# A change to a kernel

A Trainium2 kernel in Tile for eight cores. Each change is traced through the code before it is run; then its result is given, and at the end why.

## The inputs

From the reference program:

~~~python
kernel_name = 'mk_seq_postln_d2_jaxref_r8_db498f'
~~~

The reference program's inputs, by name, type and shape, before any split over the cores:

~~~text
L0_attn_x: bfloat16 [1, 1024, 256]
L0_attn_Wqkv: bfloat16 [256, 768]
L0_attn_bqkv: bfloat16 [768]
L0_attn_Wo: bfloat16 [256, 256]
L0_attn_bo: bfloat16 [256]
L0_ffn_w_gate: bfloat16 [256, 1024]
L0_ffn_w_up: bfloat16 [256, 1024]
L0_ffn_w_down: bfloat16 [1024, 256]
L1_attn_in_proj_w: bfloat16 [1024, 256]
L1_attn_conv_w: bfloat16 [512, 4]
L1_attn_conv_b: bfloat16 [512]
L1_attn_x_proj_w: bfloat16 [48, 512]
L1_attn_dt_proj_w: bfloat16 [512, 16]
L1_attn_dt_proj_b: bfloat16 [512]
L1_attn_A_log: bfloat16 [512, 16]
L1_attn_D: bfloat16 [512]
L1_attn_out_proj_w: bfloat16 [256, 512]
L1_ffn_gate_w: bfloat16 [16, 256]
L1_ffn_w_gate_up: bfloat16 [16, 256, 352]
L1_ffn_w_down: bfloat16 [16, 176, 256]
L1_ffn_shared_gate_up: bfloat16 [256, 704]
L1_ffn_shared_down: bfloat16 [352, 256]
~~~

## The kernel

This version passes the check below. Parts that the changes do not touch are left out, as marked.

~~~python
import numpy as np
import concourse.bass as bass
from concourse import mybir
AF = mybir.ActivationFunctionType
ALU = mybir.AluOpType
BF = mybir.dt.bfloat16
F16 = mybir.dt.float16
F32 = mybir.dt.float32
I32 = mybir.dt.int32
GROUPS = [list(range(8))]
EPS = 1e-5
STEPS = [[0], [1], [2], [3], [4, 5], [6, 7]]
def input_shard_spec():
    return {"L1_attn_A_log": (("core_a", "core_b", "hbm"), None)}
def _tables():
    import ml_dtypes
    bf = ml_dtypes.bfloat16
    p = np.arange(128)
    mk = np.zeros((8, 128, 128), np.float32)
    for r in range(8):
        k = np.maximum(0, -((-(p - r)) // 8))
        for q in range(4):
# ... lines 23 to 27 left out
    ident = np.eye(128, dtype=np.float32)
    sel = np.zeros((128, 8, 8, 16), np.float32)
# ... lines 30 to 34 left out
    for base in (0, 32):
        for n in range(16):
            selbc[base + n, :, n] = 1.0
    sely = np.zeros((128, 4, 32), np.float32)
# ... lines 39 to 42 left out
    big = np.concatenate(
        [ident, mr.reshape(128, 32), sel.reshape(128, 1024), selbc.reshape(128, 128)], axis=1
    )
    return mk.astype(bf), big.astype(bf), np.concatenate([ident, sely.reshape(128, 128)], 1).astype(np.float32)
def hi_view(ap2d):
    return ap2d.bitcast(BF).rearrange("p (n two) -> p n two", two=2)[:, :, 1]
def kernel(tc, ins, outs):
    nc = tc.nc
    V, S, G, T = nc.vector, nc.scalar, nc.gpsimd, nc.tensor
# ... lines 52 to 59 left out
    ) as pp:
        def ps(shape=(128, 512), dt=F32):
            return pp.tile(list(shape), dt, name="ps", tag="ps")
        def pacc(shape=(128, 4, 128), dt=F32):
            return pp.tile(list(shape), dt, name="pacc", tag="pacc", bufs=3)
        def sb(shape, dt, name):
            return wp.tile(list(shape), dt, name=name)
        acm = tc.sbuf_pool(name="attn", bufs=1)
        ap_ = acm.__enter__()
        def sa(shape, dt, name):
            return ap_.tile(list(shape), dt, name=name)
# ... lines 71 to 73 left out
        big = sb([128, 128 + 32 + 1024 + 128], BF, "big")
# ... lines 75 to 111 left out
        wd = sb([128, 2, 4, 256], BF, "wd")
        dma(out=wd[:], in_=ins["L0_ffn_w_down"].rearrange("(f p j) m -> p f j m", f=2, j=4))
        dma(out=big[:, 160:1312], in_=big_d[:, 160:1312])
        win = sb([128, 8, 256], BF, "win")
# ... lines 116 to 121 left out
        wout = sb([128, 2, 512], BF, "wout")
        dma(out=wout[:], in_=ins["L1_attn_out_proj_w"].rearrange("(k p) d -> p k d", p=128))
        xpw = sb([48, 512], BF, "xpw")
# ... lines 125 to 127 left out
        egu = sb([128, 2, 16, 352], BF, "egu")
        def load_egu(k):
            dma(out=egu[:, k], in_=ins["L1_ffn_w_gate_up"].rearrange("e (k p) n -> k p e n", p=128)[k])
        dtw = sb([128, 4, 16], BF, "dtw")
# ... lines 132 to 134 left out
        dtT = sb([81, 4, 128], BF, "dtT")
# ... lines 136 to 140 left out
        cwb = sb([128, 4, 4], BF, "cwb")
        cbb = sb([128, 2, 4], BF, "cbb")
# ... lines 143 to 151 left out
        alog = sb([128, 8], BF, "alog")
        dma(out=alog[:], in_=ins["L1_attn_A_log"].rearrange("(g j) n -> (j n) g", g=8))
        edn = sb([128, 22, 256], BF, "edn")
        dma(out=edn[:], in_=ins["L1_ffn_w_down"].rearrange("e i m -> (e i) m").rearrange("(k p) m -> p k m", p=128))
        gw = sb([16, 256], BF, "gw")
        dma(out=gw[:], in_=ins["L1_ffn_gate_w"][:, :])
        sdn = sb([128, 3, 256], BF, "sdn")
        dma(out=sdn[:, 0:2, :], in_=ins["L1_ffn_shared_down"][0:256].rearrange("(k p) n -> p k n", p=128))
        dma(out=sdn[0:96, 2, :], in_=ins["L1_ffn_shared_down"][256:352])
        ident = big[:, 0:128]
        mr = big[:, 128:160]
        sel = big[:, 160:1184].rearrange("p (g m) -> p g m", g=8)
        selbc = big[:, 1184:1312]
        identf = idf[:, 0:128]
        sely = idf[:, 128:256].rearrange("p (g m) -> p g m", g=4)
        ident16 = sb([128, 128], F16, "ident16")
        V.tensor_copy(ident16[:], ident)
        ones = sb([128, 512], BF, "ones")
# ... lines 170 to 174 left out
        mhalf = sb([128, 1], F32, "mhalf")
        G.memset(mhalf[:], -0.5)
        def layernorm(y, name):
            st = rp.tile([128, 6], F32, name=name + "st", tag="lnst")
            mv = rp.tile([128, 2], F32, name=name + "mv", tag="lnmv")
            ve = rp.tile([128, 1], F32, name=name + "ve", tag="lnve")
            rs = rp.tile([128, 1], F32, name=name + "rs", tag="lnrs")
            V.bn_stats(st[:], y)
            V.bn_aggr(mv[:], st[:])
            V.tensor_scalar(ve[:], mv[:, 1:2], EPS, None, ALU.add)
            G.tensor_tensor(rs[:], ve[:], mhalf[:], ALU.pow)
            return mv, rs
        def transpose_split(xn, dst_hi, dst_lo, pst):
            for k in range(2):
                T.transpose(pst[:, k, :], xn[:, 128 * k : 128 * k + 128], identf)
            S.activation(dst_hi, pst[:], AF.Copy)
            V.tensor_tensor(dst_lo, pst[:], dst_hi, ALU.subtract)
        PE_ONLY = {mybir.EngineType.PE}
# ... lines 193 to 201 left out
        vv = sa([128, 8, 16, 32], BF, "vv")
        def warm(n):
            p = ps()
            for _ in range(n):
                for q in range(4):
                    T.matmul(p[32 * q : 32 * q + 32, :], ones[:, 0:32], ones[:], start=True, stop=True)
        def keep(t_, start=False):
            for q in range(4):
                T.matmul(
                    t_[32 * q : 32 * q + 32, :], zq[:], ones[:], start=start, stop=True, skip_group_check=True
                )
        def xtrans(h):
            pt = pacc((128, 2, 4, 128), BF)
            for b in range(4):
                for k in range(2):
                    T.transpose(pt[:, k, b, :], xall[:, 4 * h + b, 128 * k : 128 * k + 128], ident)
            for k in range(2):
                (V.tensor_copy if k == 0 else S.copy)(
                    xT[:, k, 512 * h : 512 * h + 512], pt[:, k].rearrange("p b s -> p (b s)")
                )
        def qtrans():
            pt = pacc((128, 2, 128), BF)
            for k in range(2):
                T.transpose(pt[:, k, :], xown[:, 128 * k : 128 * k + 128], ident)
            V.tensor_copy(xoT[:], pt[:])
        def qproj():
            pq = pacc((128, 2, 2, 128))
            for c in range(2):
# ... lines 230 to 238 left out
            V.tensor_tensor(ql[:], pq[:], qh[:], ALU.subtract)
        def kproj(c, h):
            p = ps()
            for k in range(2):
# ... lines 243 to 253 left out
            )
        def vproj(b2):
            p = ps((128, 2, 256))
            for b in range(2):
                kb = 2 * b2 + b
                for k in range(2):
                    T.matmul(
                        p[:, b, :], xT[:, k, 128 * kb : 128 * kb + 128], wqkv[:, k, 512:768], start=(k == 0), stop=(k == 1)
                    )
            dst = vv[:, 2 * b2 : 2 * b2 + 2]
            pv = p[:].rearrange("p b (h d) -> p b h d", d=16)
            S.copy(dst[:, :, :, 0:16], pv)
            V.tensor_tensor(dst[:, :, :, 16:32], pv, dst[:, :, :, 0:16], ALU.subtract)
        def scores(step):
            banks = [ps() for _ in range(4)]
            off = 0
            for kb in step:
                tt = 128 - 16 * kb
                ks = slice(128 * kb, 128 * kb + 128)
                qs = slice(16 * kb, 128)
                def dst(g, c):
                    return banks[g][:, off + 2 * c * tt : off + 2 * (c + 1) * tt].rearrange("p (e t) -> p e t", e=2)
                for c in range(2):
# ... lines 277 to 295 left out
        def softnum(step, banks, n0):
            pe = ap_.tile([128, 2048], F32, name="pe", tag="pe", bufs=3)
            pb = pe[:].bitcast(BF).rearrange("p (n two) -> p n two", two=2)
            for g in range(4):
                off = 0
                for kb in step:
                    tt = 128 - 16 * kb
                    def cut(t):
                        return t[:, 4 * off : 4 * off + 16 * tt].rearrange("p (q g t) -> p q g t", q=4, g=4)[:, :, g, :]
                    S.activation(
# ... lines 306 to 313 left out
            return (pb,)
        def weighted(step, pb, po, pl):
            off = 0
            for kb in step:
# ... lines 318 to 340 left out
        rec = sb([128, 128, 4], F32, "rec")
        oT = sb([128, 4, 128], F32, "oT")
        osum = sb([128, 4, 128], F32, "osum")
        oTl = sb([128, 512], BF, "oTl")
        def acc_tiles():
            po = [pacc() for _ in range(2)]
            pl = pacc()
            return [
                t_[:].rearrange("p a x -> p (a x)").rearrange("p (g t two) -> p g t two", g=2, two=2) for t_ in po
            ], pl[:].rearrange("p a x -> p (a x)").rearrange("p (t g) -> p t g", g=4)
        def finish_cols(pl, kb):
            ts = slice(16 * kb, 16 * kb + 16)
            V.reciprocal(rec[:, ts], pl[:, ts])
# ... lines 354 to 369 left out
        with tc.manual_schedule(engines=PE_ONLY):
            warm(4)
            xtrans(0)
            qtrans()
# ... lines 374 to 422 left out
        mv, rs = layernorm(py[:], "ln1")
        x1 = sb([128, 256], F32, "x1")
        V.tensor_scalar(x1[:], py[:], mv[:, 0:1], rs[:], ALU.subtract, ALU.mult)
        acm.__exit__(None, None, None)
        mcm = tc.sbuf_pool(name="mamba", bufs=1, reuse_waits="tile")
        mp = mcm.__enter__()
        def sm_(shape, dt, name):
            return mp.tile(list(shape), dt, name=name)
        x1T = sb([128, 2, 2, 128], F16, "x1T")
        pt = ps((128, 2, 128))
        transpose_split(x1, x1T[:, 0], x1T[:, 1], pt)
        hms = []
        hls = []
        wgv = wg[:].rearrange("p k (f m j) -> p k f j m", f=2, j=4)
        wuv = wu[:].rearrange("p k (f m j) -> p k f j m", f=2, j=4)
        for f in range(2):
            pg = ps((128, 4, 128))
            pu = ps((128, 4, 128))
            for dstt, wv in ((pg, wgv), (pu, wuv)):
                for j in range(4):
                    for n, (hl, k) in enumerate(((0, 0), (0, 1), (1, 0), (1, 1))):
                        T.matmul(dstt[:, j, :], wv[:, k, f, j, :], x1T[:, hl, k, :], start=(n == 0), stop=(n == 3))
            sg = rp.tile([128, 4, 128], F32, name="sg", tag="big", bufs=18)
            h = rp.tile([128, 4, 128], F32, name="h", tag="big", bufs=18)
            kk = rp.tile([128, 4, 128], F32, name="kk", tag="big", bufs=18)
# ... lines 448 to 454 left out
            mx = rp.tile([128, 2, 128], F32, name="mx", tag="mx", bufs=2)
            mn = rp.tile([128, 2, 128], F32, name="mn", tag="mn", bufs=2)
            V.tensor_tensor(mx[:], kp[:, :, 0, :], kp[:, :, 1, :], ALU.max)
            V.tensor_tensor(mn[:], kp[:, :, 0, :], kp[:, :, 1, :], ALU.min)
            t1 = rp.tile([128, 128], F32, name="t1", tag="t1", bufs=2)
            t2 = rp.tile([128, 128], F32, name="t2", tag="t2", bufs=2)
# ... lines 461 to 463 left out
            msk = rp.tile([128, 4, 128], F32, name="msk", tag="big", bufs=18)
# ... lines 465 to 467 left out
            hm = rp.tile([128, 4, 128], F32, name="hm", tag="big", bufs=18)
            hl_ = rp.tile([128, 4, 128], BF, name="hl", tag="hl", bufs=2)
            V.tensor_tensor(hm[:], h[:], msk[:], ALU.mult)
            hmf = hm[:].rearrange("p j t -> p (j t)")
            G.tensor_tensor(hl_[:].rearrange("p j t -> p (j t)"), hmf, hi_view(hmf), ALU.subtract)
            hms.append(hi_view(hmf))
            hls.append(hl_)
        py = ps((128, 256))
        first = True
        for k in range(2):
            for hl in range(2):
# ... lines 479 to 481 left out
                )
                first = False
        for f in range(2):
            for j in range(4):
                T.matmul(
                    py[:], hms[f][:, 128 * j : 128 * j + 128], wd[:, f, j, :], start=False, stop=True, skip_group_check=True,
                )
        for f in range(2):
            for j in range(4):
                T.matmul(
                    py[:], hls[f][:, j, :], wd[:, f, j, :], start=False, stop=True, skip_group_check=True
                )
        mv, rs = layernorm(py[:], "ln2")
        x2 = sb([128, 256], F32, "x2")
        V.tensor_scalar(x2[:], py[:], mv[:, 0:1], rs[:], ALU.subtract, ALU.mult)
        snd = sb([128, 8, 2, 2, 17], F16, "snd")
        pt = ps((128, 2, 129))
# ... lines 499 to 501 left out
        for k in range(2):
            hi = snd[:, :, 0, k, :]
            lo = snd[:, :, 1, k, :]
            body = pt[:, k, 0:128].rearrange("p (s i) -> p s i", i=16)
            tail = pt[:, k, 1:129].rearrange("p (s i) -> p s i", i=16)
            S.copy(hi[:, :, 0:16], body)
            S.copy(hi[:, :, 16:17], tail[:, :, 15:16])
            V.tensor_tensor(lo[:, :, 0:16], body, hi[:, :, 0:16], ALU.subtract)
            V.tensor_tensor(lo[:, :, 16:17], tail[:, :, 15:16], hi[:, :, 16:17], ALU.subtract)
        rcv = sb([128, 8, 2, 2, 17], F16, "rcv")
        with tc.collective(replica_groups=GROUPS, shared_outs=[rcv[:]], sems=1) as cc:
            (sem,) = cc.sems
            inc = cc.remote_dma_broadcast_einops(
# ... lines 515 to 518 left out
            )
            cc.wait_inc(sem, inc, acquire=[rcv[:]])
        winT = sb([128, 2, 8, 128], BF, "winT")
        for k in range(2):
            pt = ps((128, 8, 128), BF)
            for b in range(8):
                T.transpose(pt[:, b, :], win[:, b, 128 * k : 128 * k + 128], ident)
            S.copy(winT[:, k], pt[:])
        xpT = sb([128, 4, 80], BF, "xpT")
        G.memset(xpT[:], 0.0)
        pt = ps((128, 4, 48), BF)
        xpp = sb([48, 4, 8, 16], BF, "xpp")
        G.tensor_copy(xpp[:], xpw[:].rearrange("e (s c a) -> e c s a", c=4, a=16))
        for c in range(4):
            T.transpose(pt[:, c, :], xpp[:, c].rearrange("e s a -> e (s a)"), ident[0:48, 0:48])
        for i in range(3):
            S.copy(xpT[:, :, 32 * i : 32 * i + 16], pt[:, :, 16 * ((i + 1) % 3) : 16 * ((i + 1) % 3) + 16])
        pt = ps((16, 4, 128), BF)
        for c in range(4):
            T.transpose(pt[:, c, :], dtw[:, c, :], ident)
        S.copy(dtT[64:80], pt[:])
        woutT = sb([128, 4, 256], BF, "woutT")
        pt = ps((128, 4, 256), BF)
        wop = sb([128, 2, 4, 8, 16], BF, "wop")
        for k in range(2):
            G.tensor_copy(wop[:, k], wout[:, k].rearrange("p (s c a) -> p c s a", c=4, a=16))
        for c in range(4):
            for k in range(2):
                T.transpose(pt[:, c, 128 * k : 128 * k + 128], wop[:, k, c].rearrange("p s a -> p (s a)"), ident)
        S.copy(woutT[:], pt[:])
        gwT = sb([128, 2, 16], BF, "gwT")
        pt = ps((128, 2, 16), BF)
        for k in range(2):
            T.transpose(pt[:, k, :], gw[:, 128 * k : 128 * k + 128], ident[0:16, 0:16])
        S.copy(gwT[:], pt[:])
        cw = sb([128, 4, 4], F32, "cw")
        cb = sb([128, 2, 4], F32, "cb")
        nega = sb([128, 8], F32, "nega")
        V.tensor_copy(cw[:], cwb[:])
        V.tensor_copy(cb[:], cbb[:])
        S.activation(nega[:], alog[:], AF.Exp)
        V.tensor_scalar(nega[:], nega[:], -1.0, None, ALU.mult)
        rv = rcv[:].rearrange("p r h k i -> p h k i r")
        xa = sm_([128, 4, 128], F32, "xa")
        xal = sm_([128, 4, 128], BF, "xal")
        acc = rp.tile([128, 4, 128], F32, name="acc", tag="big", bufs=18)
        for c2 in range(2):
            p = ps((128, 2, 256))
            for b in range(2):
                c = 2 * c2 + b
                dst = p[:, b, 0:136].rearrange("p (i r) -> p i r", r=8)
                for n, (hl, k) in enumerate(((0, 0), (0, 1), (1, 0), (1, 1))):
                    T.matmul(dst, winT[:, k, c, :], rv[:, hl, k], start=(n == 0), stop=(n == 3))
            for b in range(2):
                c = 2 * c2 + b
                a = acc[:, c, :]
                S.activation(a, p[:, b, 8:136], AF.Identity, scale=cw[:, c, 3:4], bias=cb[:, 0, c : c + 1])
                for k in range(3):
                    V.scalar_tensor_tensor(a, p[:, b, 5 + k : 133 + k], cw[:, c, k : k + 1], a, ALU.mult, ALU.add)
            S.activation(xa[:, 2 * c2 : 2 * c2 + 2], acc[:, 2 * c2 : 2 * c2 + 2], AF.Silu)
            src = xa[:, 2 * c2 : 2 * c2 + 2].rearrange("p c t -> p (c t)")
            V.tensor_tensor(
                xal[:, 2 * c2 : 2 * c2 + 2].rearrange("p c t -> p (c t)"), src, hi_view(src), ALU.subtract
            )
        xah = hi_view(xa[:].rearrange("p c t -> p (c t)"))
        px = ps((128, 128))
        for c in range(4):
            T.matmul(px[0:80, :], xpT[:, c, :], xah[:, 128 * c : 128 * c + 128], start=(c == 0), stop=False)
        for c in range(4):
            T.matmul(px[0:80, :], xpT[:, c, :], xal[:, c, :], start=False, stop=(c == 3))
        xd = sb([128, 2, 128], BF, "xd")
        V.memset(xd[64:96], 1.0)
        S.copy(xd[64:80, 0, :], px[64:80, :])
        V.tensor_tensor(xd[64:80, 1, :], px[64:80, :], xd[64:80, 0, :], ALU.subtract)
        S.copy(xd[0:48, 0, :], px[0:48, :])
        V.tensor_tensor(xd[0:48, 1, :], px[0:48, :], xd[0:48, 0, :], ALU.subtract)
# ... lines 595 to 598 left out
        dts = rp.tile([128, 4, 128], F32, name="dts", tag="big", bufs=18)
        S.activation(dts[:], pd[:], AF.Softplus)
        dsnd = sm_([128, 2, 4, 128], BF, "dsnd")
        usnd = sm_([128, 2, 4, 128], BF, "usnd")
        us = rp.tile([128, 4, 128], F32, name="us", tag="big", bufs=18)
        V.tensor_copy(dsnd[:, 0], dts[:])
        V.tensor_tensor(dsnd[:, 1], dts[:], dsnd[:, 0], ALU.subtract)
        V.tensor_tensor(us[:], dts[:], xa[:], ALU.mult)
        V.tensor_copy(usnd[:, 0], us[:])
        V.tensor_tensor(usnd[:, 1], us[:], usnd[:, 0], ALU.subtract)
        dall = sm_([128, 8, 128], BF, "dall")
        uall = sm_([128, 8, 128], BF, "uall")
        bcall = sm_([128, 8, 2, 128], BF, "bcall")
        with tc.collective(replica_groups=GROUPS, shared_outs=[dall[:], uall[:], bcall[0:48]], sems=3) as cc:
# ... lines 613 to 630 left out
            cc.wait_inc(s2, i2, acquire=[bcall[0:48]])
            cc.wait_inc(s0, i0, acquire=[dall[:]])
            cc.wait_inc(s1, i1, acquire=[uall[:]])
        brep = sm_([128, 1024], F32, "brep")
        crep = sm_([128, 1024], F32, "crep")
        for h in range(2):
            for base, rep in ((0, brep), (32, crep)):
# ... lines 638 to 646 left out
                S.copy(rep[:, 512 * h : 512 * h + 512], p[:])
        pyv = ps()
        dfl = dall[:].rearrange("p r t -> p (r t)")
        ufl = uall[:].rearrange("p r t -> p (r t)")
        prev = {}
        n = 0
        for h in range(2):
            cs = slice(512 * h, 512 * h + 512)
            for g in range(8):
                p1 = ps()
                T.matmul(p1[:], sel[:, g, :], dfl[:, cs], start=True, stop=True)
                p2 = ps()
                T.matmul(p2[:], sel[:, g, :], ufl[:, cs], start=True, stop=True)
                da = rp.tile([128, 512], F32, name="da", tag="big", bufs=18)
                db = rp.tile([128, 512], F32, name="db", tag="big", bufs=18)
                hh = rp.tile([128, 512], F32, name="hs", tag="big", bufs=18)
                hc = rp.tile([128, 512], F32, name="hc", tag="big", bufs=18)
                S.activation(da[:], p1[:], AF.Exp, scale=nega[:, g : g + 1])
                V.tensor_tensor(db[:], p2[:], brep[:, cs], ALU.mult)
                V.tensor_tensor_scan(
                    hh[:], da[:], db[:], 0.0 if h == 0 else prev[g][:, 511:512], ALU.mult, ALU.add
                )
                prev[g] = hh
                G.tensor_tensor(hc[:], hh[:], crep[:, cs], ALU.mult)
                q = 2 * h + g // 4
                T.matmul(
                    pyv[32 * q : 32 * q + 32, :],
                    sely[:, g % 4, :],
                    hc[:],
                    start=(g % 4 == 0),
                    stop=(g % 4 == 3),
                    skip_group_check=True,
                )
        ysb = sm_([64, 1024], F32, "ysb")
        for h in range(2):
            S.copy(ysb[:, 512 * h : 512 * h + 512], pyv[64 * h : 64 * h + 64, :])
        yrc = sm_([128, 4, 128], F32, "yrc")
        with tc.collective(replica_groups=GROUPS, shared_outs=[yrc[:]], sems=1) as cc:
            (sem,) = cc.sems
            inc = cc.remote_dma_broadcast_einops(
                yrc[:], ysb[:], remote_sem=sem, rearrange="R (c a) (S t) -> S (R a) c t", sizes={"a": 16, "t": 128}
            )
            cc.wait_inc(sem, inc, acquire=[yrc[:]])
        x2c = sm_([128, 2, 2, 128], F16, "x2c")
        for hl in range(2):
            for k in range(2):
                G.tensor_copy(x2c[:, hl, k, :].rearrange("p (i r) -> p i r", r=8), rv[:, hl, k, 1:17, :])
        zs = sm_([128, 4, 128], F32, "zs")
        xdz = sm_([128, 4, 128], F32, "xdz")
        pz = ps((128, 4, 128))
        for c in range(4):
            dst = pz[:, c, :].rearrange("p (i r) -> p i r", r=8)
            for n, (hl, k) in enumerate(((0, 0), (0, 1), (1, 0), (1, 1))):
                T.matmul(dst, winT[:, k, 4 + c, :], rv[:, hl, k, 1:17, :], start=(n == 0), stop=(n == 3))
        S.activation(zs[:], pz[:], AF.Silu)
        for c in range(4):
            V.scalar_tensor_tensor(
                xdz[:, c, :], xa[:, c, :], cb[:, 1, c : c + 1], zs[:, c, :], ALU.mult, ALU.mult
            )
        xdzf = xdz[:].rearrange("p c t -> p (c t)")
        xdzl = sm_([128, 512], BF, "xdzl")
        V.tensor_tensor(xdzl[:], xdzf, hi_view(xdzf), ALU.subtract)
        py = ps((128, 256))
        first = True
        for k in range(2):
            for hl in range(2):
                T.matmul(
                    py[:, 128 * k : 128 * k + 128], x2c[:, hl, k, :], ident16[:], start=first, stop=True,
                    skip_group_check=True,
                )
                first = False
        for c in range(4):
            ts = slice(128 * c, 128 * c + 128)
            T.matmul(py[:], hi_view(xdzf)[:, ts], woutT[:, c, :], start=False, stop=True, skip_group_check=True)
            T.matmul(py[:], xdzl[:, ts], woutT[:, c, :], start=False, stop=True, skip_group_check=True)
        yg = rp.tile([128, 512], F32, name="yg", tag="big", bufs=18)
        ygl = sb([128, 512], BF, "ygl")
        V.tensor_tensor(
            yg[:], yrc[:].rearrange("p c t -> p (c t)"), zs[:].rearrange("p c t -> p (c t)"), ALU.mult
        )
        V.tensor_tensor(ygl[:], yg[:], hi_view(yg[:]), ALU.subtract)
        for c in range(4):
            ts = slice(128 * c, 128 * c + 128)
            T.matmul(py[:], hi_view(yg[:])[:, ts], woutT[:, c, :], start=False, stop=True, skip_group_check=True)
        for c in range(4):
            ts = slice(128 * c, 128 * c + 128)
            T.matmul(py[:], ygl[:, ts], woutT[:, c, :], start=False, stop=True, skip_group_check=True)
        mv, rs = layernorm(py[:], "ln3")
        x3 = sb([128, 256], F32, "x3")
        V.tensor_scalar(x3[:], py[:], mv[:, 0:1], rs[:], ALU.subtract, ALU.mult)
        x3T = sb([128, 2, 2, 128], F16, "x3T")
        pt = ps((128, 2, 128))
        transpose_split(x3, x3T[:, 0], x3T[:, 1], pt)
        plg = ps((128, 16))
        for n, (hl, k) in enumerate(((0, 0), (0, 1), (1, 0), (1, 1))):
# ... lines 742 to 757 left out
        pg = ps()
        pu = ps()
# ... lines 760 to 762 left out
        sgs = rp.tile([128, 352], F32, name="sgs", tag="sgs", bufs=2)
        S.activation(sgs[:], pg[:, 0:352], AF.Silu)
        V.tensor_tensor(hmo[:, 2816:3168], sgs[:], pu[:, 0:352], ALU.mult)
        for e in range(16):
# ... lines 767 to 769 left out
            se = rp.tile([128, 176], F32, name="se", tag="se", bufs=3)
# ... lines 771 to 774 left out
        py = ps((128, 256))
        first = True
# ... lines 777 to 783 left out
        order = [(2816 + 128 * i, min(128, 352 - 128 * i), sdn[:, i, :]) for i in range(3)]
        order += [(128 * i, 128, edn[:, i, :]) for i in range(22)]
        for b in range(0, 25, 8):
            blk = order[b : b + 8]
            pt = ps((128, 8, 128), BF)
            hT = rp.tile([128, 8, 128], BF, name="hT", tag="hT", bufs=2)
# ... lines 790 to 817 left out
~~~

## The check

Each version is built for the chip and then run in the instruction-level simulator with its race detector on. The run must end, and the outputs must be finite and agree with the reference within bounds. A version can fail by a data race, a semaphore race, a deadlock, NaN or inf, wrong values, a read of memory that it has not written, or a refusal by the build. The simulator fills memory that was never written with NaN and refuses most reads of bytes that still belong to an earlier tile. Tile gives a tile its slot at its first write; tiles of one tag take their slots in the order in which the code first writes them, while other ready work may be reordered; a deadlock over slots is found when the kernel is built.

## Change 1, to the kernel above

~~~diff
--- before.py
+++ after.py
@@ -64,6 +64,8 @@
             return pp.tile(list(shape), dt, name="pacc", tag="pacc", bufs=3)
         def sb(shape, dt, name):
             return wp.tile(list(shape), dt, name=name)
+        order = tc.manual_schedule(engines={mybir.EngineType.PE})
+        order.__enter__()
         acm = tc.sbuf_pool(name="attn", bufs=1)
         ap_ = acm.__enter__()
         def sa(shape, dt, name):
@@ -172,6 +174,7 @@
         V.memset(zeros[:], 0.0)
         zq = sb([128, 32], BF, "zq")
         V.memset(zq[:], 0.0)
+        warmact = sb([1, 1], F32, "warmact")
         mhalf = sb([128, 1], F32, "mhalf")
         G.memset(mhalf[:], -0.5)
         def layernorm(y, name):
@@ -338,9 +341,9 @@
                             skip_group_check=True,
                         )
                 off += 16 * tt
-        rec = sb([128, 128, 4], F32, "rec")
-        oT = sb([128, 4, 128], F32, "oT")
-        osum = sb([128, 4, 128], F32, "osum")
+        rec = rp.tile([128, 128, 4], F32, name="rec", tag="big", bufs=18)
+        oT = rp.tile([128, 4, 128], F32, name="oT", tag="big", bufs=18)
+        osum = rp.tile([128, 4, 128], F32, name="osum", tag="big", bufs=18)
         oTl = sb([128, 512], BF, "oTl")
         def acc_tiles():
             po = [pacc() for _ in range(2)]
@@ -367,7 +370,7 @@
             )
         bvb = sa([128, 4, 128], BF, "bvb")
         G.tensor_copy(bvb[:], bvq[:].rearrange("p (g o) -> p g o", o=1).broadcast_to([128, 4, 128]))
-        with tc.manual_schedule(engines=PE_ONLY):
+        if True:
             warm(4)
             xtrans(0)
             qtrans()
@@ -420,6 +423,8 @@
             T.matmul(
                 py[:], oTl[:, 128 * g : 128 * g + 128], wo[:, g, :], start=False, stop=True, skip_group_check=True
             )
+        S.activation(warmact[:], mhalf[0:1], AF.Silu)
+        warm(3)
         mv, rs = layernorm(py[:], "ln1")
         x1 = sb([128, 256], F32, "x1")
         V.tensor_scalar(x1[:], py[:], mv[:, 0:1], rs[:], ALU.subtract, ALU.mult)
@@ -431,17 +436,18 @@
         x1T = sb([128, 2, 2, 128], F16, "x1T")
         pt = ps((128, 2, 128))
         transpose_split(x1, x1T[:, 0], x1T[:, 1], pt)
-        hms = []
-        hls = []
         wgv = wg[:].rearrange("p k (f m j) -> p k f j m", f=2, j=4)
         wuv = wu[:].rearrange("p k (f m j) -> p k f j m", f=2, j=4)
-        for f in range(2):
+        P4 = ((0, 0), (0, 1), (1, 0), (1, 1))
+        def gate_up(f):
             pg = ps((128, 4, 128))
             pu = ps((128, 4, 128))
             for dstt, wv in ((pg, wgv), (pu, wuv)):
                 for j in range(4):
-                    for n, (hl, k) in enumerate(((0, 0), (0, 1), (1, 0), (1, 1))):
+                    for n, (hl, k) in enumerate(P4):
                         T.matmul(dstt[:, j, :], wv[:, k, f, j, :], x1T[:, hl, k, :], start=(n == 0), stop=(n == 3))
+            return pg, pu
+        def sparse_act(f, pg, pu):
             sg = rp.tile([128, 4, 128], F32, name="sg", tag="big", bufs=18)
             h = rp.tile([128, 4, 128], F32, name="h", tag="big", bufs=18)
             kk = rp.tile([128, 4, 128], F32, name="kk", tag="big", bufs=18)
@@ -469,10 +475,58 @@
             hl_ = rp.tile([128, 4, 128], BF, name="hl", tag="hl", bufs=2)
             V.tensor_tensor(hm[:], h[:], msk[:], ALU.mult)
             hmf = hm[:].rearrange("p j t -> p (j t)")
-            G.tensor_tensor(hl_[:].rearrange("p j t -> p (j t)"), hmf, hi_view(hmf), ALU.subtract)
-            hms.append(hi_view(hmf))
-            hls.append(hl_)
-        py = ps((128, 256))
+            (G if f == 0 else V).tensor_tensor(hl_[:].rearrange("p j t -> p (j t)"), hmf, hi_view(hmf), ALU.subtract)
+            return hi_view(hmf), hl_
+        winT = sm_([128, 2, 8, 128], BF, "winT")
+        xpT = sm_([128, 4, 80], BF, "xpT")
+        xpp = sm_([48, 4, 8, 16], BF, "xpp")
+        woutT = sm_([128, 4, 256], BF, "woutT")
+        wop = sm_([128, 2, 4, 8, 16], BF, "wop")
+        gwT = sb([128, 2, 16], BF, "gwT")
+        cw = sb([128, 4, 4], F32, "cw")
+        cb = sb([128, 2, 4], F32, "cb")
+        nega = sb([128, 8], F32, "nega")
+        diag = sm_([128, 4, 5, 128], BF, "diag")
+        def prep_small():
+            G.memset(xpT[:], 0.0)
+            G.tensor_copy(xpp[:], xpw[:].rearrange("e (s c a) -> e c s a", c=4, a=16))
+            for k in range(2):
+                G.tensor_copy(wop[:, k], wout[:, k].rearrange("p (s c a) -> p c s a", c=4, a=16))
+            G.tensor_copy(cw[:], cwb[:])
+            G.tensor_copy(cb[:], cbb[:])
+            for c in range(4):
+                for k in range(4):
+                    G.tensor_scalar(diag[:, c, k, :], ident, cw[:, c, k : k + 1], None, ALU.mult)
+                G.tensor_scalar(diag[:, c, 4, :], ident, cb[:, 0, c : c + 1], None, ALU.mult)
+        def prep_win(k):
+            pt = ps((128, 8, 128), BF)
+            for b in range(8):
+                T.transpose(pt[:, b, :], win[:, b, 128 * k : 128 * k + 128], ident)
+            S.copy(winT[:, k], pt[:])
+        def prep_xp():
+            pt = pacc((128, 4, 48), BF)
+            for c in range(4):
+                T.transpose(pt[:, c, :], xpp[:, c].rearrange("e s a -> e (s a)"), ident[0:48, 0:48])
+            for i in range(3):
+                S.copy(xpT[:, :, 32 * i : 32 * i + 16], pt[:, :, 16 * ((i + 1) % 3) : 16 * ((i + 1) % 3) + 16])
+            pt = pacc((16, 4, 128), BF)
+            for c in range(4):
+                T.transpose(pt[:, c, :], dtw[:, c, :], ident)
+            S.copy(dtT[64:80], pt[:])
+        def prep_out():
+            pt = ps((128, 4, 256), BF)
+            for c in range(4):
+                for k in range(2):
+                    T.transpose(pt[:, c, 128 * k : 128 * k + 128], wop[:, k, c].rearrange("p s a -> p (s a)"), ident)
+            S.copy(woutT[:], pt[:])
+            pt = ps((128, 2, 16), BF)
+            for k in range(2):
+                T.transpose(pt[:, k, :], gw[:, 128 * k : 128 * k + 128], ident[0:16, 0:16])
+            S.copy(gwT[:], pt[:])
+        prep_small()
+        pgu = [gate_up(f) for f in range(2)]
+        acts = [sparse_act(f, *pgu[f]) for f in range(2)]
+        py = pacc((128, 256))
         first = True
         for k in range(2):
             for hl in range(2):
@@ -481,34 +535,40 @@
                     skip_group_check=True,
                 )
                 first = False
+        prep_win(0)
+        prep_win(1)
+        prep_xp()
+        prep_out()
         for f in range(2):
+            hmv, hlv = acts[f]
             for j in range(4):
                 T.matmul(
-                    py[:], hms[f][:, 128 * j : 128 * j + 128], wd[:, f, j, :], start=False, stop=True, skip_group_check=True,
-                )
-        for f in range(2):
+                    py[:], hmv[:, 128 * j : 128 * j + 128], wd[:, f, j, :], start=False, stop=True, skip_group_check=True,
+                )
+            if f == 0:
+                warm(2)
             for j in range(4):
-                T.matmul(
-                    py[:], hls[f][:, j, :], wd[:, f, j, :], start=False, stop=True, skip_group_check=True
-                )
+                T.matmul(py[:], hlv[:, j, :], wd[:, f, j, :], start=False, stop=True, skip_group_check=True)
+        warm(2)
         mv, rs = layernorm(py[:], "ln2")
         x2 = sb([128, 256], F32, "x2")
         V.tensor_scalar(x2[:], py[:], mv[:, 0:1], rs[:], ALU.subtract, ALU.mult)
-        snd = sb([128, 8, 2, 2, 17], F16, "snd")
+        snd = sm_([128, 8, 2, 2, 17], F16, "snd")
         pt = ps((128, 2, 129))
         V.memset(pt[:, :, 0:1], 0.0)
         for k in range(2):
             T.transpose(pt[:, k, 1:129], x2[:, 128 * k : 128 * k + 128], identf)
-        for k in range(2):
-            hi = snd[:, :, 0, k, :]
-            lo = snd[:, :, 1, k, :]
-            body = pt[:, k, 0:128].rearrange("p (s i) -> p s i", i=16)
-            tail = pt[:, k, 1:129].rearrange("p (s i) -> p s i", i=16)
-            S.copy(hi[:, :, 0:16], body)
-            S.copy(hi[:, :, 16:17], tail[:, :, 15:16])
-            V.tensor_tensor(lo[:, :, 0:16], body, hi[:, :, 0:16], ALU.subtract)
-            V.tensor_tensor(lo[:, :, 16:17], tail[:, :, 15:16], hi[:, :, 16:17], ALU.subtract)
-        rcv = sb([128, 8, 2, 2, 17], F16, "rcv")
+        warm(2)
+        for n, (c0, i0, i1) in enumerate(((0, 0, 16), (1, 15, 16))):
+            src = pt[:, :, c0 : c0 + 128].rearrange("p k (s i) -> p k s i", i=16)
+            if n:
+                src = src[:, :, :, 15:16]
+                i0, i1 = 16, 17
+            hi = snd[:, :, 0].rearrange("p s k i -> p k s i")[:, :, :, i0:i1]
+            lo = snd[:, :, 1].rearrange("p s k i -> p k s i")[:, :, :, i0:i1]
+            S.copy(hi, src)
+            V.tensor_tensor(lo, src, hi, ALU.subtract)
+        rcv = sm_([128, 8, 2, 2, 17], F16, "rcv")
         with tc.collective(replica_groups=GROUPS, shared_outs=[rcv[:]], sems=1) as cc:
             (sem,) = cc.sems
             inc = cc.remote_dma_broadcast_einops(
@@ -518,68 +578,50 @@
                 rearrange="R p S f -> S p R f",
             )
             cc.wait_inc(sem, inc, acquire=[rcv[:]])
-        winT = sb([128, 2, 8, 128], BF, "winT")
-        for k in range(2):
-            pt = ps((128, 8, 128), BF)
-            for b in range(8):
-                T.transpose(pt[:, b, :], win[:, b, 128 * k : 128 * k + 128], ident)
-            S.copy(winT[:, k], pt[:])
-        xpT = sb([128, 4, 80], BF, "xpT")
-        G.memset(xpT[:], 0.0)
-        pt = ps((128, 4, 48), BF)
-        xpp = sb([48, 4, 8, 16], BF, "xpp")
-        G.tensor_copy(xpp[:], xpw[:].rearrange("e (s c a) -> e c s a", c=4, a=16))
-        for c in range(4):
-            T.transpose(pt[:, c, :], xpp[:, c].rearrange("e s a -> e (s a)"), ident[0:48, 0:48])
-        for i in range(3):
-            S.copy(xpT[:, :, 32 * i : 32 * i + 16], pt[:, :, 16 * ((i + 1) % 3) : 16 * ((i + 1) % 3) + 16])
-        pt = ps((16, 4, 128), BF)
-        for c in range(4):
-            T.transpose(pt[:, c, :], dtw[:, c, :], ident)
-        S.copy(dtT[64:80], pt[:])
-        woutT = sb([128, 4, 256], BF, "woutT")
-        pt = ps((128, 4, 256), BF)
-        wop = sb([128, 2, 4, 8, 16], BF, "wop")
-        for k in range(2):
-            G.tensor_copy(wop[:, k], wout[:, k].rearrange("p (s c a) -> p c s a", c=4, a=16))
-        for c in range(4):
-            for k in range(2):
-                T.transpose(pt[:, c, 128 * k : 128 * k + 128], wop[:, k, c].rearrange("p s a -> p (s a)"), ident)
-        S.copy(woutT[:], pt[:])
-        gwT = sb([128, 2, 16], BF, "gwT")
-        pt = ps((128, 2, 16), BF)
-        for k in range(2):
-            T.transpose(pt[:, k, :], gw[:, 128 * k : 128 * k + 128], ident[0:16, 0:16])
-        S.copy(gwT[:], pt[:])
-        cw = sb([128, 4, 4], F32, "cw")
-        cb = sb([128, 2, 4], F32, "cb")
-        nega = sb([128, 8], F32, "nega")
-        V.tensor_copy(cw[:], cwb[:])
-        V.tensor_copy(cb[:], cbb[:])
-        S.activation(nega[:], alog[:], AF.Exp)
-        V.tensor_scalar(nega[:], nega[:], -1.0, None, ALU.mult)
         rv = rcv[:].rearrange("p r h k i -> p h k i r")
         xa = sm_([128, 4, 128], F32, "xa")
         xal = sm_([128, 4, 128], BF, "xal")
-        acc = rp.tile([128, 4, 128], F32, name="acc", tag="big", bufs=18)
+        xih = sm_([128, 4, 136], BF, "xih")
+        xil = sm_([128, 4, 136], BF, "xil")
+        zs = sm_([128, 4, 128], F32, "zs")
         for c2 in range(2):
             p = ps((128, 2, 256))
             for b in range(2):
                 c = 2 * c2 + b
                 dst = p[:, b, 0:136].rearrange("p (i r) -> p i r", r=8)
-                for n, (hl, k) in enumerate(((0, 0), (0, 1), (1, 0), (1, 1))):
+                for n, (hl, k) in enumerate(P4):
                     T.matmul(dst, winT[:, k, c, :], rv[:, hl, k], start=(n == 0), stop=(n == 3))
+            S.copy(xih[:, 2 * c2 : 2 * c2 + 2], p[:, :, 0:136])
+            V.tensor_tensor(xil[:, 2 * c2 : 2 * c2 + 2], p[:, :, 0:136], xih[:, 2 * c2 : 2 * c2 + 2], ALU.subtract)
+        pz = ps((128, 4, 128))
+        def zproj(c):
+            dst = pz[:, c, :].rearrange("p (i r) -> p i r", r=8)
+            for n, (hl, k) in enumerate(P4):
+                T.matmul(dst, winT[:, k, 4 + c, :], rv[:, hl, k, 1:17, :], start=(n == 0), stop=(n == 3))
+        zproj(0)
+        zproj(1)
+        for c2 in range(2):
+            pc = ps((128, 2, 128))
+            first = True
             for b in range(2):
                 c = 2 * c2 + b
-                a = acc[:, c, :]
-                S.activation(a, p[:, b, 8:136], AF.Identity, scale=cw[:, c, 3:4], bias=cb[:, 0, c : c + 1])
-                for k in range(3):
-                    V.scalar_tensor_tensor(a, p[:, b, 5 + k : 133 + k], cw[:, c, k : k + 1], a, ALU.mult, ALU.add)
-            S.activation(xa[:, 2 * c2 : 2 * c2 + 2], acc[:, 2 * c2 : 2 * c2 + 2], AF.Silu)
+                T.matmul(pc[:, b, :], diag[:, c, 4, :], ones[:, 0:128], start=first, stop=True, skip_group_check=True)
+                first = False
+                for xi in (xih, xil):
+                    for k in range(4):
+                        T.matmul(
+                            pc[:, b, :], diag[:, c, k, :], xi[:, c, 5 + k : 133 + k], start=False, stop=True,
+                            skip_group_check=True,
+                        )
+            S.activation(xa[:, 2 * c2 : 2 * c2 + 2], pc[:], AF.Silu)
             src = xa[:, 2 * c2 : 2 * c2 + 2].rearrange("p c t -> p (c t)")
             V.tensor_tensor(
                 xal[:, 2 * c2 : 2 * c2 + 2].rearrange("p c t -> p (c t)"), src, hi_view(src), ALU.subtract
             )
+        zproj(2)
+        zproj(3)
+        S.activation(zs[:], pz[:], AF.Silu)
+        S.activation(warmact[:], nega[0:1, 0:1], AF.Softplus)
         xah = hi_view(xa[:].rearrange("p c t -> p (c t)"))
         px = ps((128, 128))
         for c in range(4):
@@ -588,24 +630,26 @@
             T.matmul(px[0:80, :], xpT[:, c, :], xal[:, c, :], start=False, stop=(c == 3))
         xd = sb([128, 2, 128], BF, "xd")
         V.memset(xd[64:96], 1.0)
-        S.copy(xd[64:80, 0, :], px[64:80, :])
+        V.tensor_copy(xd[64:80, 0, :], px[64:80, :])
         V.tensor_tensor(xd[64:80, 1, :], px[64:80, :], xd[64:80, 0, :], ALU.subtract)
-        S.copy(xd[0:48, 0, :], px[0:48, :])
-        V.tensor_tensor(xd[0:48, 1, :], px[0:48, :], xd[0:48, 0, :], ALU.subtract)
         pd = ps((128, 4, 128))
         for c in range(4):
             T.matmul(pd[:, c, :], dtT[64:81, c, :], xd[64:81, 0, :], start=True, stop=False)
             T.matmul(pd[:, c, :], dtT[64:80, c, :], xd[64:80, 1, :], start=False, stop=True)
         dts = rp.tile([128, 4, 128], F32, name="dts", tag="big", bufs=18)
         S.activation(dts[:], pd[:], AF.Softplus)
+        V.tensor_copy(xd[0:48, 0, :], px[0:48, :])
+        V.tensor_tensor(xd[0:48, 1, :], px[0:48, :], xd[0:48, 0, :], ALU.subtract)
         dsnd = sm_([128, 2, 4, 128], BF, "dsnd")
         usnd = sm_([128, 2, 4, 128], BF, "usnd")
         us = rp.tile([128, 4, 128], F32, name="us", tag="big", bufs=18)
-        V.tensor_copy(dsnd[:, 0], dts[:])
-        V.tensor_tensor(dsnd[:, 1], dts[:], dsnd[:, 0], ALU.subtract)
+        def flat(t):
+            return t.rearrange("p c t -> p (c t)")
+        S.copy(flat(dsnd[:, 0]), hi_view(flat(dts[:])))
+        G.tensor_tensor(flat(dsnd[:, 1]), flat(dts[:]), hi_view(flat(dts[:])), ALU.subtract)
         V.tensor_tensor(us[:], dts[:], xa[:], ALU.mult)
-        V.tensor_copy(usnd[:, 0], us[:])
-        V.tensor_tensor(usnd[:, 1], us[:], usnd[:, 0], ALU.subtract)
+        S.copy(flat(usnd[:, 0]), hi_view(flat(us[:])))
+        V.tensor_tensor(flat(usnd[:, 1]), flat(us[:]), hi_view(flat(us[:])), ALU.subtract)
         dall = sm_([128, 8, 128], BF, "dall")
         uall = sm_([128, 8, 128], BF, "uall")
         bcall = sm_([128, 8, 2, 128], BF, "bcall")
@@ -631,10 +675,13 @@
             cc.wait_inc(s2, i2, acquire=[bcall[0:48]])
             cc.wait_inc(s0, i0, acquire=[dall[:]])
             cc.wait_inc(s1, i1, acquire=[uall[:]])
+        S.activation(nega[:], alog[:], AF.Exp)
+        V.tensor_scalar(nega[:], nega[:], -1.0, None, ALU.mult)
         brep = sm_([128, 1024], F32, "brep")
         crep = sm_([128, 1024], F32, "crep")
+        warm(3)
         for h in range(2):
-            for base, rep in ((0, brep), (32, crep)):
+            for base, rep_ in ((0, brep), (32, crep)):
                 p = ps()
                 for hl in range(2):
                     T.matmul(
@@ -644,42 +691,97 @@
                         start=(hl == 0),
                         stop=(hl == 1),
                     )
-                S.copy(rep[:, 512 * h : 512 * h + 512], p[:])
-        pyv = ps()
+                S.copy(rep_[:, 512 * h : 512 * h + 512], p[:])
+        x2c = sm_([128, 2, 2, 128], F16, "x2c")
+        xds = sm_([128, 4, 128], F32, "xds")
+        xdz = sm_([128, 4, 128], F32, "xdz")
+        xdzf = flat(xdz[:])
+        xdzl = sm_([128, 512], BF, "xdzl")
+        pyo = pacc((128, 256))
+        def side(n):
+            if n == 2:
+                for hl in range(2):
+                    for k in range(2):
+                        G.tensor_copy(x2c[:, hl, k, :].rearrange("p (i r) -> p i r", r=8), rv[:, hl, k, 1:17, :])
+                first = True
+                for k in range(2):
+                    for hl in range(2):
+                        T.matmul(
+                            pyo[:, 128 * k : 128 * k + 128], x2c[:, hl, k, :], ident16[:], start=first, stop=True,
+                            skip_group_check=True,
+                        )
+                        first = False
+            if n == 3:
+                for c in range(4):
+                    S.activation(xds[:, c, :], xa[:, c, :], AF.Copy, scale=cb[:, 1, c : c + 1])
+            if n == 4:
+                G.tensor_tensor(xdzf, flat(xds[:]), flat(zs[:]), ALU.mult)
+            if n == 7:
+                G.tensor_tensor(xdzl[:], xdzf, hi_view(xdzf), ALU.subtract)
+            if n == 10:
+                for c in range(4):
+                    ts = slice(128 * c, 128 * c + 128)
+                    T.matmul(
+                        pyo[:], hi_view(xdzf)[:, ts], woutT[:, c, :], start=False, stop=True, skip_group_check=True
+                    )
+                    T.matmul(pyo[:], xdzl[:, ts], woutT[:, c, :], start=False, stop=True, skip_group_check=True)
+        pyv = pacc()
+        pyvf = pyv[:].rearrange("p a x -> p (a x)")
         dfl = dall[:].rearrange("p r t -> p (r t)")
         ufl = uall[:].rearrange("p r t -> p (r t)")
+        ysb = sm_([64, 1024], F32, "ysb")
         prev = {}
-        n = 0
-        for h in range(2):
+        units = [(h, g) for h in range(2) for g in range(8)]
+        def spread(h, g):
             cs = slice(512 * h, 512 * h + 512)
-            for g in range(8):
-                p1 = ps()
-                T.matmul(p1[:], sel[:, g, :], dfl[:, cs], start=True, stop=True)
-                p2 = ps()
-                T.matmul(p2[:], sel[:, g, :], ufl[:, cs], start=True, stop=True)
-                da = rp.tile([128, 512], F32, name="da", tag="big", bufs=18)
-                db = rp.tile([128, 512], F32, name="db", tag="big", bufs=18)
-                hh = rp.tile([128, 512], F32, name="hs", tag="big", bufs=18)
-                hc = rp.tile([128, 512], F32, name="hc", tag="big", bufs=18)
-                S.activation(da[:], p1[:], AF.Exp, scale=nega[:, g : g + 1])
+            p1 = ps()
+            T.matmul(p1[:], sel[:, g, :], dfl[:, cs], start=True, stop=True)
+            p2 = ps()
+            T.matmul(p2[:], sel[:, g, :], ufl[:, cs], start=True, stop=True)
+            return p1, p2
+        def collect(h, g, hc):
+            q = 2 * h + g // 4
+            T.matmul(
+                pyvf[32 * q : 32 * q + 32, :],
+                sely[:, g % 4, :],
+                hc[:],
+                start=(g % 4 == 0),
+                stop=(g % 4 == 3),
+                skip_group_check=True,
+            )
+        ahead = [spread(*units[0]), spread(*units[1])]
+        late = []
+        for n, (h, g) in enumerate(units):
+            cs = slice(512 * h, 512 * h + 512)
+            p1, p2 = ahead.pop(0)
+            da = rp.tile([128, 512], F32, name="da", tag="big", bufs=18)
+            db = rp.tile([128, 512], F32, name="db", tag="big", bufs=18)
+            hh = rp.tile([128, 512], F32, name="hs", tag="big", bufs=18)
+            hc = rp.tile([128, 512], F32, name="hc", tag="big", bufs=18)
+            S.activation(da[:], p1[:], AF.Exp, scale=nega[:, g : g + 1])
+            if n % 4 == 2:
+                us_ = rp.tile([128, 512], F32, name="uc", tag="big", bufs=18)
+                S.copy(us_[:], p2[:])
+                G.tensor_tensor(db[:], us_[:], brep[:, cs], ALU.mult)
+            else:
                 V.tensor_tensor(db[:], p2[:], brep[:, cs], ALU.mult)
-                V.tensor_tensor_scan(
-                    hh[:], da[:], db[:], 0.0 if h == 0 else prev[g][:, 511:512], ALU.mult, ALU.add
-                )
-                prev[g] = hh
-                G.tensor_tensor(hc[:], hh[:], crep[:, cs], ALU.mult)
-                q = 2 * h + g // 4
-                T.matmul(
-                    pyv[32 * q : 32 * q + 32, :],
-                    sely[:, g % 4, :],
-                    hc[:],
-                    start=(g % 4 == 0),
-                    stop=(g % 4 == 3),
-                    skip_group_check=True,
-                )
-        ysb = sm_([64, 1024], F32, "ysb")
-        for h in range(2):
-            S.copy(ysb[:, 512 * h : 512 * h + 512], pyv[64 * h : 64 * h + 64, :])
+            V.tensor_tensor_scan(
+                hh[:], da[:], db[:], 0.0 if h == 0 else prev[g][:, 511:512], ALU.mult, ALU.add
+            )
+            prev[g] = hh
+            (V if n == 15 else G).tensor_tensor(hc[:], hh[:], crep[:, cs], ALU.mult)
+            if n + 2 < 16:
+                ahead.append(spread(*units[n + 2]))
+            late.append((h, g, hc))
+            if len(late) > 2:
+                collect(*late.pop(0))
+            side(n)
+            if n == 9:
+                S.copy(ysb[:, 0:512], pyvf[0:64, :])
+        for l in late:
+            collect(*l)
+        S.copy(ysb[:, 512:1024], pyvf[64:128, :])
+        warm(2)
         yrc = sm_([128, 4, 128], F32, "yrc")
         with tc.collective(replica_groups=GROUPS, shared_outs=[yrc[:]], sems=1) as cc:
             (sem,) = cc.sems
@@ -687,50 +789,20 @@
                 yrc[:], ysb[:], remote_sem=sem, rearrange="R (c a) (S t) -> S (R a) c t", sizes={"a": 16, "t": 128}
             )
             cc.wait_inc(sem, inc, acquire=[yrc[:]])
-        x2c = sm_([128, 2, 2, 128], F16, "x2c")
-        for hl in range(2):
-            for k in range(2):
-                G.tensor_copy(x2c[:, hl, k, :].rearrange("p (i r) -> p i r", r=8), rv[:, hl, k, 1:17, :])
-        zs = sm_([128, 4, 128], F32, "zs")
-        xdz = sm_([128, 4, 128], F32, "xdz")
-        pz = ps((128, 4, 128))
-        for c in range(4):
-            dst = pz[:, c, :].rearrange("p (i r) -> p i r", r=8)
-            for n, (hl, k) in enumerate(((0, 0), (0, 1), (1, 0), (1, 1))):
-                T.matmul(dst, winT[:, k, 4 + c, :], rv[:, hl, k, 1:17, :], start=(n == 0), stop=(n == 3))
-        S.activation(zs[:], pz[:], AF.Silu)
-        for c in range(4):
-            V.scalar_tensor_tensor(
-                xdz[:, c, :], xa[:, c, :], cb[:, 1, c : c + 1], zs[:, c, :], ALU.mult, ALU.mult
-            )
-        xdzf = xdz[:].rearrange("p c t -> p (c t)")
-        xdzl = sm_([128, 512], BF, "xdzl")
-        V.tensor_tensor(xdzl[:], xdzf, hi_view(xdzf), ALU.subtract)
-        py = ps((128, 256))
-        first = True
-        for k in range(2):
-            for hl in range(2):
-                T.matmul(
-                    py[:, 128 * k : 128 * k + 128], x2c[:, hl, k, :], ident16[:], start=first, stop=True,
-                    skip_group_check=True,
-                )
-                first = False
-        for c in range(4):
-            ts = slice(128 * c, 128 * c + 128)
-            T.matmul(py[:], hi_view(xdzf)[:, ts], woutT[:, c, :], start=False, stop=True, skip_group_check=True)
-            T.matmul(py[:], xdzl[:, ts], woutT[:, c, :], start=False, stop=True, skip_group_check=True)
+        py = pyo
         yg = rp.tile([128, 512], F32, name="yg", tag="big", bufs=18)
-        ygl = sb([128, 512], BF, "ygl")
-        V.tensor_tensor(
-            yg[:], yrc[:].rearrange("p c t -> p (c t)"), zs[:].rearrange("p c t -> p (c t)"), ALU.mult
-        )
-        V.tensor_tensor(ygl[:], yg[:], hi_view(yg[:]), ALU.subtract)
-        for c in range(4):
-            ts = slice(128 * c, 128 * c + 128)
-            T.matmul(py[:], hi_view(yg[:])[:, ts], woutT[:, c, :], start=False, stop=True, skip_group_check=True)
-        for c in range(4):
-            ts = slice(128 * c, 128 * c + 128)
-            T.matmul(py[:], ygl[:, ts], woutT[:, c, :], start=False, stop=True, skip_group_check=True)
+        ygl = sm_([128, 512], BF, "ygl")
+        for i in range(2):
+            cs = slice(256 * i, 256 * i + 256)
+            V.tensor_tensor(yg[:, cs], flat(yrc[:])[:, cs], flat(zs[:])[:, cs], ALU.mult)
+            V.tensor_tensor(ygl[:, cs], yg[:, cs], hi_view(yg[:])[:, cs], ALU.subtract)
+        for i in range(2):
+            for lo in range(2):
+                for c in (2 * i, 2 * i + 1):
+                    ts = slice(128 * c, 128 * c + 128)
+                    lh = ygl[:, ts] if lo else hi_view(yg[:])[:, ts]
+                    T.matmul(py[:], lh, woutT[:, c, :], start=False, stop=True, skip_group_check=True)
+        warm(2)
         mv, rs = layernorm(py[:], "ln3")
         x3 = sb([128, 256], F32, "x3")
         V.tensor_scalar(x3[:], py[:], mv[:, 0:1], rs[:], ALU.subtract, ALU.mult)
@@ -781,10 +853,10 @@
                     skip_group_check=True,
                 )
                 first = False
-        order = [(2816 + 128 * i, min(128, 352 - 128 * i), sdn[:, i, :]) for i in range(3)]
-        order += [(128 * i, 128, edn[:, i, :]) for i in range(22)]
+        blocks = [(2816 + 128 * i, min(128, 352 - 128 * i), sdn[:, i, :]) for i in range(3)]
+        blocks += [(128 * i, 128, edn[:, i, :]) for i in range(22)]
         for b in range(0, 25, 8):
-            blk = order[b : b + 8]
+            blk = blocks[b : b + 8]
             pt = ps((128, 8, 128), BF)
             hT = rp.tile([128, 8, 128], BF, name="hT", tag="hT", bufs=2)
             for i, (c0, w, _) in enumerate(blk):
@@ -815,3 +887,4 @@
             cc.wait_inc(sem, inc, acquire=[fin[:]])
         dma(out=out[0].rearrange("(r p) f -> p r f", r=8), in_=fin[:])
         mcm.__exit__(None, None, None)
+        order.__exit__(None, None, None)
~~~

### Trace

1. The diff, hunk by hunk.
 - `order` opens a PE manual schedule over the whole kernel. The inner `with` becomes `if True:`, and the last hunk exits it.
 - `warmact`, a [1,1] F32 tile, is added.
 - `rec`, `oT`, `osum` move to tag `big` (2048 bytes each, 18 slots).
 - A Silu on `warmact` and `warm(3)` come before ln1.
 - The feed-forward is split into `gate_up` and `sparse_act`. `winT`, `xpT`, `xpp`, `woutT`, `wop` move to the mamba pool; `cw`, `cb`, `nega`, `gwT` are declared earlier; `diag` is new; the `prep_*` functions are new.
 - `py` moves to `pacc`, the `prep_win`, `prep_xp` and `prep_out` calls sit inside it, and the down matmuls are reordered.
 - `snd` and `rcv` move to the mamba pool, and the hi/lo copies are merged.
 - The old prep block is removed, `nega`'s writes included. The convolution goes onto PE through `xih`, `xil`, `diag`. `zproj` moves earlier. A Softplus on `warmact` is added.
 - The `xd`, `dsnd`, `usnd` copies change engine.
 - `nega`'s Exp and negate return after the second collective.
 - The scan gets look-ahead, late `collect`, and `side(n)`. The tail uses `pyo`.
 - The list `order` becomes `blocks`.

2. PE order. Does code order on PE need a `ps` slot that only a later PE instruction can free? `gate_up(0)` and `gate_up(1)` hold four `ps` tiles, whose readers are the V and S work of `sparse_act`. The following `prep_win` tiles wait only for those readers or for S copies. Each `warm` tile has no reader and is free after its own matmuls. The `ps` slot count is in a left-out line, but `pacc` takes 3 of the 8 banks, so `ps` can have at most 5. No printed reader of these four tiles waits on a later PE instruction, so no cycle is seen.

3. `pacc`, 3 slots. `py` takes one and `prep_xp` two, both of those drained by `S.copy`. In the scan `pyv` is first written by `collect` at n=2, just before `side(2)` writes `pyo`. Two are live together, which fits.

4. The scan, by hand. Two units ahead hold four `ps` tiles. At n=0, `da` on S reads `p1` and `db` on V reads `p2`; then `spread(*units[2])` can reuse a bank of theirs. At n=2 `late` has three entries and unit 0 is collected. At n=9 unit 7 is collected before `S.copy(ysb[:, 0:512], pyvf[0:64, :])`, so quadrants 0 and 1 (units 0 to 7) are complete. At n=15 unit 13 is collected; the trailing loop collects 14 and 15 before `pyvf[64:128, :]` is read. Tag `big` at n=7 holds eight `hs`, three `hc`, `da`, `db` and perhaps `uc`: about 14 of 18. Enough.

5. GpSimd operands. For n%4==2, is PSUM handed to G? The `S.copy(us_[:], p2[:])` comes first and G reads `us_` and `brep`, both in SBUF. The `diag` products read `ident`, `cw`, `cb` in SBUF, and `side` reads `rv`, `xds`, `zs`. The PSUM page of the Trainium skill forbids GpSimd any PSUM access; none is made.

6. Convolution flags. In `pc` only the first matmul of each c2 has `start=True`. By the Trainium skill's PSUM page that clears the bits of the whole bank in the quadrants written, so b=1's first matmul overwrites and the rest add. The bias is `diag[:, c, 4, :]` against ones: one diagonal entry per output partition, giving `cb`. The taps read columns 5+k to 133+k: 5:133 for k=0 and 8:136 for k=3, inside 136. In `pz` each c finishes its four matmuls before the next c clears bits, and clearing leaves data, so the split between `zproj(1)` and `zproj(2)` keeps values.

7. The `snd` copies. For n=0, columns 0:128 fill i 0:16. For n=1, c0=1 and index 15 give column 16+16s into i=16, as before. The largest column read is 128, inside 129, and column 0 is memset. Equal.

8. `rcv` in the mamba pool. Could a peer write it while attention tiles still hold those bytes here? The pool uses `reuse_waits="tile"` and the collective names `shared_outs=[rcv[:]]`. Collectives carry ready signals that peers wait for, so a receiver can hold senders off until the buffer is free. The printed lines do not show a missing edge, though how the ready signal is tied to reused bytes is not visible. Left as a small risk.

9. Writers of the moved tiles. `cw` and `cb` are written in `prep_small` before `diag` uses them. `xpT` is memset there before `prep_xp` fills parts of it. `xpp` and `wop` are written there before their transposes. `winT` is filled by `prep_win(0)` and `prep_win(1)`; `gwT` and `woutT` by `prep_out`. `mhalf` is memset before the first `warmact` read. `ones` was written earlier. All close.

10. That leaves `nega`. It is declared as `nega = sb([128, 8], F32, "nega")`; a declaration writes nothing. The added line `S.activation(warmact[:], nega[0:1, 0:1], AF.Softplus)` reads it after `zproj(3)`. Who wrote it by then? The old writers, `S.activation(nega[:], alog[:], AF.Exp)` and the `V.tensor_scalar` with -1.0, are deleted with the old prep block. `prep_small` writes `xpT`, `xpp`, `wop`, `cw`, `cb`, `diag` and no `nega`. `prep_win`, `prep_xp` and `prep_out` do not write it either.

11. Could the reinserted writers run first? They stand after the second collective's `cc.wait_inc(s1, i1, acquire=[uall[:]])`. Tile builds dependencies in program order, so the Softplus has no earlier write to depend on, while the later Exp is a write after a read and must follow it. Also, the Exp follows in code a collective that sends data produced after this Softplus. Only PE is under manual schedule, but reordering on ACT cannot turn a later write into an earlier one for this read. The read therefore meets unwritten bytes on every schedule.

12. Does the harmless purpose save it? `warmact` feeds nothing, so no output would carry the NaN. The read itself remains: `nega` is a tile in `wp` with no value at partition 0, column 0, and under Tile it has no slot before its first write. Either the build stops at a read of a tile never written or the simulator does at uninitialised memory. The later scan's use, `scale=nega[:, g : g + 1]`, does follow both writes and is sound.

13. Remaining places. `order` as the schedule's name is kept alive by renaming the list to `blocks`. `yg` and `ygl` are filled in two halves of 256 before the matmuls that read them. The SBUF total cannot be formed, since the attention pool's sizes are largely left out; about 19 KiB leaves `wp` while about 22 KiB enters the mamba pool over reused space.

14. Weighing. One fault is certain on every schedule: the Softplus warm-up reads `nega` before any instruction has written it. The `rcv` placement and the space sum are only possible risks and rank below it. The forecast is a failure by a read of memory never written. The remaining doubt is whether it is reported as such, as a NaN on the way, or as a build refusal.

Verdict before the run: it reads memory that it has not written, or goes out of bounds (chance of passing: 4 in 100).

### Result

The version read memory that it had not written, or went out of bounds.

~~~text
concourse.bass_interp.WorkerFailure: Worker process crashed during simulation: 1 (exit code 1), 2 (exit code 1), 3 (exit code 1), 4 (exit code 1), 5 (exit code 1), 6 (exit code 1), 7 (exit code 1), 8 (exit code 1)
Worker 1 raised RuntimeError: Attempt to read data for sbuf tensor nega_957 (id: 74) accessed memory that's uninitialized
(The other workers' errors are in this exception's `raised`, and on stderr.)
~~~

## Trying a fix

Step 10 found this fault: `nega_957` is the tile `nega`, read by the Softplus on `warmact` before any write. The repair must supply written bytes; `zs[0:1, 0, 0:1]` does, and also keeps the Softplus behind the Silu, which `mhalf` would not.

~~~diff
--- before.py
+++ after.py
@@ -622,5 +622,5 @@
         zproj(3)
         S.activation(zs[:], pz[:], AF.Silu)
-        S.activation(warmact[:], nega[0:1, 0:1], AF.Softplus)
+        S.activation(warmact[:], zs[0:1, 0, 0:1], AF.Softplus)
         xah = hi_view(xa[:].rearrange("p c t -> p (c t)"))
         px = ps((128, 128))
~~~

The Silu into `zs` precedes the patched line and covers the element read, so the read has a written source. No tile is added, and the failing version had already been built, so slots and space should stand. The first use of `nega` left is its Exp write. What remains is what the early stop hid: a race around `rcv` in the reused pool, or wrong values in the convolution or scan. `dall` already lives in that pool, which makes the first less likely. Chance of passing: 87 in 100.

The patched version passed the check.

The run confirms that the read of unwritten bytes is gone and that nothing behind it trips the check; the patched version was not run on a chip. The patch cures the fault and keeps the warm-up. It gives up the Softplus's freedom to run before the Silu into `zs`, an order that the cure itself does not need. A memset of `nega` beside that of `mhalf` would be another place to mend; no run tested it.

## Why change 1 failed

The rule comes from the check and the message: a read such as this activation's needs an earlier write of those bytes, even where the result feeds nothing. Before change 1 the Exp and the negate of `nega` stood in the prep block, ahead of each printed use of the tile, and no Softplus on `warmact` existed.

On a chip the result would likely be unharmed: `warmact` is read by no printed instruction, and both later writes of `nega` precede the scan's `scale=nega[:, g : g + 1]`. Softplus of stale bytes only lands in `warmact`, so only the checker objects (not run).

The trace in hindsight. The forecast was right, by the real cause. Steps 10 and 11 decided it, and both hold. Step 12 left open whether the build or the simulator would object; it was the simulator, so the build had already accepted the slots and the space.

Step 2 rested on the unprinted `ps` slot count, step 8 on an unseen edge for `rcv`, and step 13 on a space sum that could not be formed. The patched version passes with all three places unchanged, which settles them for the check; on a chip they are not run.

To carry over. When a change moves a tile's initialisation later, or adds a dummy activation to warm a table, check that every read of that tile, or of the dummy's operand, follows in program order a write of the bytes that it reads.
